# A change to a kernel

A Trainium2 kernel in Tile. Each change is traced through the code before it is run; then its result is given, and at the end why.

## The reference

~~~python
import numpy as np
import jax
import jax.numpy as jnp
def _softmax(x, axis=-1):
    return jax.nn.softmax(x, axis=axis)
def _gelu(x):
    return jax.nn.gelu(x, approximate=True)
def _silu(x):
    return jax.nn.silu(x)
def _sigmoid(x):
    return jax.nn.sigmoid(x)
def _layernorm(x, axis=-1, eps=1e-05):
    m = jnp.mean(x, axis=axis, keepdims=True)
    v = jnp.var(x, axis=axis, keepdims=True)
    return (x - m) / jnp.sqrt(v + eps)
def _scatter_add(tgt, idx, src, axis=0):
    return tgt.at[idx].add(src)
def _segment_sum(src, seg, n):
    return jax.ops.segment_sum(src, seg, n)
kernel_name = 'mk_adaln_d1_jaxref_r4_ba4b26'
def setup_inputs(seed: int=0):
    np.random.seed(seed)
    _w = jnp.asarray
    def _L0_attn_setup():
        import jax, jax.numpy as jnp
        import numpy as np
        NUM_HEADS = 16
        key = jax.random.key(seed)
        k1, k2, k3, k4 = jax.random.split(key, 4)
        B, N, D = (4, 512, 256)
        inputs = jax.random.normal(k1, (B, N, D), dtype=jnp.float32)
        w_in = jax.random.normal(k2, (3 * D, D), dtype=jnp.float32) * D ** (-0.5)
        w_out = jax.random.normal(k3, (D, D), dtype=jnp.float32) * D ** (-0.5)
        b_out = jax.random.normal(k4, (D,), dtype=jnp.float32) * 0.02
        return {'inputs': inputs, 'w_in': w_in, 'w_out': w_out, 'b_out': b_out}
    _L0_attn_in = _L0_attn_setup()
    def _L0_ffn_setup():
        import jax, jax.numpy as jnp
        import numpy as np
        DIM = 256
        def _reference_tuple_inner(x, W_r, W_k, W_v, mu_r, mu_k):
            B, T, C = x.shape
            x_prev = jnp.concatenate([jnp.zeros((B, 1, C), x.dtype), x[:, :-1, :]], axis=1)
            xr = mu_r * x + (1.0 - mu_r) * x_prev
            xk = mu_k * x + (1.0 - mu_k) * x_prev
            r = jax.nn.sigmoid(jnp.einsum('btc,dc->btd', xr, W_r))
            k = jnp.einsum('btc,dc->btd', xk, W_k)
            k_act = jnp.square(jax.nn.relu(k))
            out = r * jnp.einsum('btc,dc->btd', k_act, W_v)
            new_state = x[:, -1, :]
            return (out, new_state)
        key = jax.random.key(seed)
        ks = jax.random.split(key, 6)
        B, T, C = (8, 512, DIM)
        x = jax.random.normal(ks[0], (B, T, C), dtype=jnp.float32)
        s = 1.0 / np.sqrt(C)
        W_r = jax.random.uniform(ks[1], (C, C), jnp.float32, -s, s)
        W_k = jax.random.uniform(ks[2], (C, C), jnp.float32, -s, s)
        W_v = jax.random.uniform(ks[3], (C, C), jnp.float32, -s, s)
        mu_r = jax.random.uniform(ks[4], (C,), jnp.float32)
        mu_k = jax.random.uniform(ks[5], (C,), jnp.float32)
        return {'x': x, 'W_r': W_r, 'W_k': W_k, 'W_v': W_v, 'mu_r': mu_r, 'mu_k': mu_k}
    _L0_ffn_in = _L0_ffn_setup()
    _L0_c = _w((lambda *s: np.random.randn(*s).astype(np.float32) * 0.05)(8, 256))
    _L0_wmod = _w((lambda *s: np.random.randn(*s).astype(np.float32) * 0.05)(256, 6 * 256) * 256 ** (-0.5))
    _d = {'L0_attn_inputs': _L0_attn_in['inputs'], 'L0_attn_w_in': _L0_attn_in['w_in'], 'L0_attn_w_out': _L0_attn_in['w_out'], 'L0_attn_b_out': _L0_attn_in['b_out'], 'L0_ffn_W_r': _L0_ffn_in['W_r'], 'L0_ffn_W_k': _L0_ffn_in['W_k'], 'L0_ffn_W_v': _L0_ffn_in['W_v'], 'L0_ffn_mu_r': _L0_ffn_in['mu_r'], 'L0_ffn_mu_k': _L0_ffn_in['mu_k'], 'L0_c': _L0_c, 'L0_wmod': _L0_wmod}
    _x0 = _d['L0_attn_inputs']
    _d['L0_attn_inputs'] = jax.random.normal(jax.random.fold_in(jax.random.key(seed), 1), (8, 1024, 256), dtype=_x0.dtype)
    del _x0
    return _d
def reference(L0_attn_inputs, L0_attn_w_in, L0_attn_w_out, L0_attn_b_out, L0_ffn_W_r, L0_ffn_W_k, L0_ffn_W_v, L0_ffn_mu_r, L0_ffn_mu_k, L0_c, L0_wmod):
    def _L0_attn_ref(inputs, w_in, w_out, b_out):
        import jax, jax.numpy as jnp
        import numpy as np
        NUM_HEADS = 16
        B, N, D = inputs.shape
        H = NUM_HEADS
        Hd = D // H
        qkv = jnp.einsum('bnd,ed->bne', inputs, w_in)
        q, k, v = jnp.split(qkv, 3, axis=-1)
        q = q.reshape(B, N, H, Hd).transpose(0, 2, 1, 3)
        k = k.reshape(B, N, H, Hd).transpose(0, 2, 1, 3)
        v = v.reshape(B, N, H, Hd).transpose(0, 2, 1, 3)
        scores = jnp.einsum('bhqd,bhkd->bhqk', q, k) * Hd ** (-0.5)
        causal = jnp.triu(jnp.ones((N, N), dtype=bool), k=1)
        scores = jnp.where(causal, -jnp.inf, scores)
        attn = jax.nn.softmax(scores, axis=-1)
        out = jnp.einsum('bhqk,bhkd->bhqd', attn, v)
        out = out.transpose(0, 2, 1, 3).reshape(B, N, D)
        return jnp.einsum('bnd,ed->bne', out, w_out) + b_out
    def _L0_ffn_ref(x, W_r, W_k, W_v, mu_r, mu_k):
        import jax, jax.numpy as jnp
        import numpy as np
        DIM = 256
        def _reference_tuple_inner(x, W_r, W_k, W_v, mu_r, mu_k):
            B, T, C = x.shape
            x_prev = jnp.concatenate([jnp.zeros((B, 1, C), x.dtype), x[:, :-1, :]], axis=1)
            xr = mu_r * x + (1.0 - mu_r) * x_prev
            xk = mu_k * x + (1.0 - mu_k) * x_prev
            r = jax.nn.sigmoid(jnp.einsum('btc,dc->btd', xr, W_r))
            k = jnp.einsum('btc,dc->btd', xk, W_k)
            k_act = jnp.square(jax.nn.relu(k))
            out = r * jnp.einsum('btc,dc->btd', k_act, W_v)
            new_state = x[:, -1, :]
            return (out, new_state)
        return _reference_tuple_inner(x, W_r, W_k, W_v, mu_r, mu_k)[0]
    x = L0_attn_inputs
    mod = (_silu(L0_c) @ L0_wmod).reshape(L0_c.shape[0], 6, 1, -1)
    sa, ca, ga, sb, cb, gb = (mod[:, 0], mod[:, 1], mod[:, 2], mod[:, 3], mod[:, 4], mod[:, 5])
    ga = (2 * (ga >= 0) - 1) * jnp.maximum(jnp.abs(ga), 0.25)
    gb = (2 * (gb >= 0) - 1) * jnp.maximum(jnp.abs(gb), 0.25)
    h = _layernorm(x, axis=-1) * (1 + ca) + sa
    x = x + ga * _L0_attn_ref(h, L0_attn_w_in, L0_attn_w_out, L0_attn_b_out)
    h = _layernorm(x, axis=-1) * (1 + cb) + sb
    x = x + gb * _L0_ffn_ref(h, L0_ffn_W_r, L0_ffn_W_k, L0_ffn_W_v, L0_ffn_mu_r, L0_ffn_mu_k)
    return x
_drawn_inputs = setup_inputs
def setup_inputs(seed=0):
    import zlib
    import numpy as np
    out = dict(_drawn_inputs(seed))
    spreads = {}
    factors = {'L0_attn_b_out': 25.454,
     'L0_ffn_W_r': 8.0,
     'L0_ffn_W_k': 3.02,
     'L0_ffn_W_v': 2.769,
     'L0_ffn_mu_r': 8.0,
     'L0_ffn_mu_k': 5.006}
    for name, (base, spread) in spreads.items():
        noise = np.random.default_rng([zlib.crc32(name.encode()), seed]).standard_normal(out[name].shape)
        drawn = base * np.exp(spread * noise) if base else spread * noise
        out[name] = jnp.asarray(drawn.astype(out[name].dtype))
    for name, factor in factors.items():
        out[name] = (out[name] * factor).astype(out[name].dtype)
    return out
~~~

## The kernel

This version passes the check below. Lines that stand in the diff are not repeated here, as marked.

~~~python
from contextlib import ExitStack
# ... lines 2 to 8 stand in the diff
ALU = mybir.AluOpType
AX = mybir.AxisListType
PSUM = bass.MemoryType.PSUM
P = 128
B, N, D = 8, 1024, 256
H, HD = 16, 16
DC = D // P
CW = 512
NC = N // CW
NT = CW // P
# ... lines 19 to 39 stand in the diff
    tc: tile.TileContext,
    x: bass.AP,
    wqk: bass.AP,
    wv: bass.AP,
    wo: bass.AP,
    b_out: bass.AP,
    w_r: bass.AP,
    w_k: bass.AP,
    w_v: bass.AP,
    mu_r: bass.AP,
    mu_k: bass.AP,
    cT: bass.AP,
    wmod: bass.AP,
    out: bass.AP,
):
# ... lines 55 to 80 stand in the diff
        nc.sync.dma_start(
            wgate[:, :, n, :],
            wmod[:, k * D : (k + 1) * D].rearrange("(c p) e -> p c e", p=P),
        )
    wo_sb = load(wo, D, "wo_sb")
    wr_sb = load(w_r, D, "wr_sb")
    wk_sb = load(w_k, D, "wk_sb")
    wfv_sb = load(w_v, D, "wfv_sb")
    mus = const.tile([P, 2, DC], F32, tag="mus", name="mus")
    for n, mu in enumerate((mu_r, mu_k)):
        nc.sync.dma_start(mus[:, n, :], mu.rearrange("(c p) -> p c", p=P))
    b_bc = const.tile([P, D], F32, tag="b_bc", name="b_bc")
# ... lines 93 to 111 stand in the diff
        for f in range(DC):
            at = (n * DC + f) * B
            for c in range(DC):
                nc.tensor.matmul(
                    pm[:, at : at + B],
                    wm[:, c, f * P : (f + 1) * P],
                    scT[:, c, :],
                    start=(c == 0),
                    stop=(c == DC - 1),
                )
    nc.vector.tensor_copy(modT.rearrange("p k f b -> p (k f b)"), pm[:, : 4 * DC * B])
# ... lines 123 to 470 stand in the diff
    L0_attn_w_out,
    L0_attn_b_out,
    L0_ffn_W_r,
    L0_ffn_W_k,
    L0_ffn_W_v,
    L0_ffn_mu_r,
    L0_ffn_mu_k,
    L0_c,
    L0_wmod,
):
    import numpy as np
    import concourse.bacc as bacc
    from concourse.bass_utils import run_bass_kernel_spmd
    w_in = np.asarray(L0_attn_w_in)
    qk = np.zeros((2, H, ST, D), w_in.dtype)
    qk[:, :, :HD] = w_in[: 2 * D].reshape(2, H, HD, D)
    given = {
        "x": L0_attn_inputs,
        "wqk": qk.reshape(2 * H * ST, D).T,
        "wv": w_in[2 * D :].T,
        "wo": np.asarray(L0_attn_w_out).T,
        "b_out": L0_attn_b_out,
        "w_r": np.asarray(L0_ffn_W_r).T,
        "w_k": np.asarray(L0_ffn_W_k).T,
        "w_v": np.asarray(L0_ffn_W_v).T,
        "mu_r": L0_ffn_mu_r,
        "mu_k": L0_ffn_mu_k,
        "cT": np.asarray(L0_c).T,
        "wmod": L0_wmod,
    }
    nc = bacc.Bacc("TRN2", target_bir_lowering=False, num_devices=1)
    arrays, args = {}, []
    for name, a in given.items():
        a = np.ascontiguousarray(a)
        arrays[f"in_{name}"] = a
        args.append(
            nc.dram_tensor(
                f"in_{name}", a.shape, mybir.dt.from_np(a.dtype), kind="ExternalInput"
            ).ap()
        )
    args.append(nc.dram_tensor("out_0", (B, N, D), F32, kind="ExternalOutput").ap())
    with tile.TileContext(nc) as tc:
        adaln_block(tc, *args)
    r = run_bass_kernel_spmd(nc, [arrays], core_ids=[0])
    return r.results[0]["out_0"]
~~~

## The check

Each version is built for the chip and then run in the instruction-level simulator with its race detector on. The run must end, and the outputs must be finite and agree with the reference within bounds. A version can fail by a data race, a semaphore race, a deadlock, NaN or inf, wrong values, a read of memory that it has not written, or a refusal by the build. The simulator fills memory that was never written with NaN and refuses most reads of bytes that still belong to an earlier tile. Tile gives a tile its slot at its first write; tiles of one tag take their slots in the order in which the code first writes them, while other ready work may be reordered; a deadlock over slots is found when the kernel is built.

## Change 1, to the kernel above

~~~diff
--- before.py
+++ after.py
@@ -2,7 +2,7 @@
 import concourse.bass as bass
 import concourse.tile as tile
 from concourse import mybir
-from concourse.masks import make_causal_mask, make_identity
+from concourse.masks import make_identity
 from concourse._compat import with_exitstack
 F32 = mybir.dt.float32
 AF = mybir.ActivationFunctionType
@@ -19,21 +19,17 @@
 HG = 4
 NG = H // HG
 ST = 32
+AUG = HD + 1
 EPS = 1e-5
 SCALE = HD**-0.5
 MASKED = -1e30
-def merge(main, fill):
-    done = 0
-    for n, step in enumerate(main):
-        step()
-        upto = (n + 1) * len(fill) // len(main)
-        while done < upto:
-            fill[done]()
-            done += 1
-    for step in fill[done:]:
-        step()
-def part(steps, n, of):
-    return steps[n * len(steps) // of : (n + 1) * len(steps) // of]
+LOWEST = -3e38
+KEPT = 2 * NG
+STEPS = (
+    [(0, i, True) for i in range(NT)]
+    + [(1, i, False) for i in range(NT)]
+    + [(1, i, True) for i in range(NT)]
+)
 @with_exitstack
 def adaln_block(
     ctx: ExitStack,
@@ -55,26 +51,35 @@
     nc = tc.nc
     const = ctx.enter_context(tc.tile_pool(name="const", bufs=1))
     sb = ctx.enter_context(tc.tile_pool(name="sb", bufs=1))
-    psp = ctx.enter_context(tc.tile_pool(name="psp", bufs=3, space=PSUM))
-    pso = ctx.enter_context(tc.tile_pool(name="pso", bufs=2, space=PSUM))
-    def ps(name):
-        return psp.tile([P, 1024], F32, tag="ps", name=name)
-    stages = [(b, c) for b in range(B) for c in range(NC)]
-    S = [dict() for _ in stages]
-    def load_x(s):
-        b, c = stages[s]
-        S[s]["x"] = sb.tile([P, NT, D], F32, tag="x", bufs=4, name=f"x{s}")
-        nc.sync.dma_start(
-            S[s]["x"],
-            x[b, c * CW : (c + 1) * CW, :].rearrange("(t p) d -> p t d", p=P),
-        )
-    load_x(0)
+    ps_t = ctx.enter_context(tc.tile_pool(name="ps_t", bufs=2, space=PSUM))
+    ps_s = ctx.enter_context(tc.tile_pool(name="ps_s", bufs=1, space=PSUM))
+    ps_o = ctx.enter_context(tc.tile_pool(name="ps_o", bufs=1, space=PSUM))
+    ps_f = ctx.enter_context(tc.tile_pool(name="ps_f", bufs=1, space=PSUM))
+    def bank(name):
+        return ps_f.tile([P, CW], F32, tag="f", name=name)
+    A = {(b, c): {} for b in range(B) for c in range(NC)}
+    G = [dict() for _ in range(B)]
+    U = [dict() for _ in range(B * NG)]
+    def tokens(ap, b, c):
+        return ap[b, c * CW : (c + 1) * CW, :].rearrange("(t p) d -> p t d", p=P)
+    def load_xa(b, c):
+        A[b, c]["xa"] = sb.tile([P, NT, D], F32, tag="xa", name=f"xa{b}_{c}")
+        nc.sync.dma_start(A[b, c]["xa"], tokens(x, b, c))
+    load_xa(0, 0)
     def load(ap, cols, name):
         t = const.tile([P, DC, cols], F32, tag=name, name=name)
         nc.sync.dma_start(t, ap.rearrange("(c p) e -> p c e", p=P))
         return t
     scT = load(cT, B, "scT")
-    wqk_sb = load(wqk, 2 * NG * P, "wqk_sb")
+    wqk_sb = const.tile([P, DC, 2 * D], F32, tag="wqk_sb", name="wqk_sb")
+    for c in range(DC):
+        padded = sb.tile([P, 2 * H, ST], F32, tag="h", bufs=2, name=f"padded{c}")
+        nc.sync.dma_start(
+            padded, wqk[c * P : (c + 1) * P, :].rearrange("p (h e) -> p h e", e=ST)
+        )
+        nc.vector.tensor_copy(
+            wqk_sb[:, c, :].rearrange("p (h e) -> p h e", e=HD), padded[:, :, :HD]
+        )
     wv_sb = load(wv, D, "wv_sb")
     wgate = const.tile([P, DC, 2, D], F32, tag="wgate", name="wgate")
     for n, k in enumerate((2, 5)):
@@ -93,19 +98,40 @@
     nc.sync.dma_start(b_bc, b_out.partition_broadcast(P))
     ident = const.tile([P, P], F32, tag="ident", name="ident")
     make_identity(nc, ident)
-    mask = const.tile([P, P], F32, tag="mask", name="mask")
-    make_causal_mask(nc, mask, MASKED)
+    mask = const.tile([P, CW], F32, tag="mask", name="mask")
+    nc.gpsimd.memset(mask, 0.0)
+    nc.gpsimd.affine_select(
+        out=mask[:, CW - P :],
+        in_=mask[:, CW - P :],
+        pattern=[[-1, P]],
+        compare_op=ALU.is_ge,
+        fill=MASKED,
+        base=0,
+        channel_multiplier=1,
+    )
     m_half = const.tile([P, NT], F32, tag="m_half", name="m_half")
     nc.gpsimd.memset(m_half, -0.5)
-    imus = const.tile([P, 2, DC], F32, tag="imus", name="imus")
-    nc.vector.tensor_scalar(imus, mus, -1.0, 1.0, ALU.mult, ALU.add)
+    q_of, k_of = [], []
+    for u in range(KEPT):
+        q_of.append(const.tile([P, N], F32, tag=f"q{u}", name=f"q{u}"))
+        k_of.append(const.tile([P, N], F32, tag=f"k{u}", name=f"k{u}"))
+        (nc.vector if u % 2 else nc.gpsimd).memset(k_of[u], 1.0)
+    v_of = []
+    for n in range(2 * NC):
+        v_of.append(const.tile([P, NT, H, ST], F32, tag=f"v{n}", name=f"v{n}"))
+        (nc.vector if n % 2 else nc.gpsimd).memset(
+            v_of[n].rearrange("p t h e -> p (t h e)"), 1.0
+        )
+    def v_tile(b, i):
+        return v_of[(b * NC + i // NT) % (2 * NC)][:, i % NT]
     modT = const.tile([P, 4, DC, B], F32, tag="modT", name="modT")
     sg = const.tile([P, DC, B], F32, tag="sg", name="sg")
-    nc.scalar.activation(sg, scT, AF.Sigmoid)
+    nc.scalar.activation(sg, scT, AF.Tanh, scale=0.5)
+    nc.vector.tensor_scalar(sg, sg, 1.0, 0.5, ALU.add, ALU.mult)
     nc.vector.tensor_mul(scT, scT, sg)
-    pm = ps("pm")
+    pm = bank("pm")
     for n, k in enumerate((0, 1, 3, 4)):
-        wm = sb.tile([P, DC, D], F32, tag="hT", name=f"wm{n}")
+        wm = sb.tile([P, DC, D], F32, tag="h", bufs=2, name=f"wm{n}")
         nc.sync.dma_start(
             wm, wmod[:, k * D : (k + 1) * D].rearrange("(c p) e -> p c e", p=P)
         )
@@ -123,348 +149,417 @@
     for n in (1, 3):
         nc.vector.tensor_scalar_add(modT[:, n], modT[:, n], 1.0)
     SHIFT_A, SCALE_A, SHIFT_B, SCALE_B = range(4)
-    G = [dict() for _ in range(B)]
     def gates(b):
-        scb = sb.tile([P, DC, P], F32, tag="scb", name=f"scb{b}")
+        scb = sb.tile([P, DC, P], F32, tag="sums", bufs=2, name=f"scb{b}")
         nc.gpsimd.tensor_copy(scb, scT[:, :, b : b + 1].to_broadcast([P, DC, P]))
-        pg = ps(f"pg{b}")
+        pg = bank(f"pg{b}")
         for c in range(DC):
             nc.tensor.matmul(
-                pg[:, : 2 * D],
+                pg,
                 scb[:, c, :],
                 wgate[:, c].rearrange("p n e -> p (n e)"),
                 start=(c == 0),
                 stop=(c == DC - 1),
             )
-        both = sb.tile([P, 2, 2 * D], F32, tag="ka", name=f"gates{b}")
+        both = sb.tile([P, 2, 2 * D], F32, tag="h", bufs=2, name=f"gates{b}")
         sign, gate = both[:, 0, :], both[:, 1, :]
-        nc.vector.tensor_scalar(sign, pg[:, : 2 * D], 0.0, 2.0, ALU.is_ge, ALU.mult)
-        nc.scalar.activation(gate, pg[:, : 2 * D], AF.Abs)
+        nc.vector.tensor_scalar(sign, pg, 0.0, 2.0, ALU.is_ge, ALU.mult)
+        nc.scalar.activation(gate, pg, AF.Abs)
         nc.gpsimd.tensor_scalar_max(gate, gate, 0.25)
         nc.vector.scalar_tensor_tensor(gate, sign, -1.0, gate, ALU.add, ALU.mult)
-        G[b]["wo"] = sb.tile([P, DC, D], F32, tag="wob", name=f"wob{b}")
-        G[b]["wv"] = sb.tile([P, DC, D], F32, tag="wvb", name=f"wvb{b}")
-        G[b]["bias"] = sb.tile([P, D], F32, tag="biasb", name=f"biasb{b}")
+        nc.vector.tensor_scalar_mul(gate[:, D:], gate[:, D:], 0.5)
+        G[b]["wo"] = sb.tile([P, DC, D], F32, tag="wob", bufs=2, name=f"wob{b}")
+        G[b]["wv"] = sb.tile([P, DC, D], F32, tag="wvb", bufs=2, name=f"wvb{b}")
+        G[b]["bias"] = sb.tile([P, D], F32, tag="biasb", bufs=2, name=f"biasb{b}")
         for n, (to, of) in enumerate(((G[b]["wo"], wo_sb), (G[b]["wv"], wfv_sb))):
             for c in range(DC):
                 nc.gpsimd.tensor_mul(
                     to[:, c, :], of[:, c, :], gate[:, n * D : (n + 1) * D]
                 )
         nc.gpsimd.tensor_mul(G[b]["bias"], b_bc, gate[:, :D])
-    def layernorm(s, tag):
-        xt = S[s]["x"]
-        st = sb.tile([P, NT, 6], F32, tag="st", bufs=2, name=f"st{tag}{s}")
-        mv = sb.tile([P, NT, 2], F32, tag="mv", bufs=2, name=f"mv{tag}{s}")
-        rs = sb.tile([P, NT], F32, tag="rs", bufs=2, name=f"rs{tag}{s}")
+    def statistics(xt, S, tag):
+        st = sb.tile([P, NT, 6], F32, tag="st", bufs=2, name=f"st{tag}")
+        mv = sb.tile([P, NT, 2], F32, tag="mv", bufs=2, name=f"mv{tag}")
+        rs = sb.tile([P, NT], F32, tag="rs", bufs=2, name=f"rs{tag}")
         for t in range(NT):
             nc.vector.bn_stats(st[:, t, :], xt[:, t, :])
             nc.vector.bn_aggr(mv[:, t, :], st[:, t, :])
         nc.vector.tensor_scalar_add(rs, mv[:, :, 1], EPS)
         nc.gpsimd.tensor_tensor(rs, rs, m_half, ALU.pow)
-        h = sb.tile([P, NT, D], F32, tag="h", name=f"h{tag}{s}")
+        S["mv"], S["rs"] = mv, rs
+    def normalise(xt, S, tag):
+        h = sb.tile([P, NT, D], F32, tag="h", bufs=2, name=f"h{tag}")
         for t in range(NT):
             nc.vector.tensor_scalar(
                 h[:, t, :],
                 xt[:, t, :],
-                mv[:, t, 0:1],
-                rs[:, t : t + 1],
+                S["mv"][:, t, 0:1],
+                S["rs"][:, t : t + 1],
                 ALU.subtract,
                 ALU.mult,
             )
         return h
-    def transposed(h, to, b, shift, scale, name):
-        pt = ps(name)
-        for c in range(DC):
-            for t in range(NT):
-                nc.tensor.transpose(
-                    pt[:, c * CW + t * P : c * CW + (t + 1) * P],
-                    h[:, t, c * P : (c + 1) * P],
-                    ident,
-                )
-        for c in range(DC):
-            nc.scalar.activation(
-                to[c],
-                pt[:, c * CW : (c + 1) * CW],
-                AF.Identity,
-                bias=modT[:, shift, c, b : b + 1],
-                scale=modT[:, scale, c, b : b + 1],
+    def transposed(h, to, b, d, shift, scale, name):
+        pt = bank(name)
+        for t in range(NT):
+            nc.tensor.transpose(
+                pt[:, t * P : (t + 1) * P], h[:, t, d * P : (d + 1) * P], ident
             )
-    def prep(s):
-        b, c = stages[s]
-        A = S[s]
+        nc.scalar.activation(
+            to,
+            pt,
+            AF.Identity,
+            bias=modT[:, shift, d, b : b + 1],
+            scale=modT[:, scale, d, b : b + 1],
+        )
+    def rows(to, lhs, rhs, ts):
+        for n, t in enumerate(ts):
+            for d in range(DC):
+                nc.tensor.matmul(
+                    to[:, n * D : (n + 1) * D],
+                    lhs[:, d, t * P : (t + 1) * P],
+                    rhs[:, d, :],
+                    start=(d == 0),
+                    stop=(d == DC - 1),
+                )
+    def prep(b, c):
+        S = A[b, c]
+        def stats():
+            statistics(S["xa"], S, f"a{b}_{c}")
         def norm():
-            A["h"] = layernorm(s, "a")
-        def turn():
-            A["hT"] = sb.tile([P, DC, CW], F32, tag="hT", name=f"hT{s}")
-            to = [A["hT"][:, d, :] for d in range(DC)]
-            transposed(A["h"], to, b, SHIFT_A, SCALE_A, f"pta{s}")
-        def qk(g):
-            pq = ps(f"pq{s}_{g}")
-            for n in range(2):
-                at = (n * NG + g) * P
-                for d in range(DC):
-                    nc.tensor.matmul(
-                        pq[:, n * CW : (n + 1) * CW],
-                        wqk_sb[:, d, at : at + P],
-                        A["hT"][:, d, :],
-                        start=(d == 0),
-                        stop=(d == DC - 1),
+            S["h"] = normalise(S["xa"], S, f"a{b}_{c}")
+            nxt = b * NC + c + 1
+            if nxt < B * NC:
+                load_xa(nxt // NC, nxt % NC)
+        def turn(d):
+            if d == 0:
+                S["hT"] = sb.tile([P, DC, CW], F32, tag="hT", name=f"hT{b}_{c}")
+            transposed(S["h"], S["hT"][:, d, :], b, d, SHIFT_A, SCALE_A, f"pta{b}_{c}_{d}")
+        def qk(n, half):
+            pq = bank(f"pq{b}_{c}_{n}_{half}")
+            at = n * D + half * P
+            for d in range(DC):
+                nc.tensor.matmul(
+                    pq,
+                    wqk_sb[:, d, at : at + P],
+                    S["hT"][:, d, :],
+                    start=(d == 0),
+                    stop=(d == DC - 1),
+                )
+            w = sb.tile([P, CW], F32, tag="qk", bufs=2, name=f"qk{b}_{c}_{n}_{half}")
+            if n == 0:
+                nc.scalar.mul(w, pq, SCALE)
+            else:
+                nc.scalar.copy(w, pq)
+            for g2 in range(2):
+                to = (q_of, k_of)[n][(b * NG + 2 * half + g2) % KEPT]
+                for j in range(HG):
+                    nc.sync.dma_start(
+                        to[j * ST : j * ST + HD, c * CW : (c + 1) * CW],
+                        w[(g2 * HG + j) * HD : (g2 * HG + j + 1) * HD, :],
                     )
-            q = sb.tile([P, CW], F32, tag="q", bufs=2 * NG, name=f"q{s}_{g}")
-            k = sb.tile([P, CW], F32, tag="k", bufs=3 * NG, name=f"k{s}_{g}")
-            nc.scalar.mul(q, pq[:, :CW], SCALE)
-            nc.scalar.copy(k, pq[:, CW:])
-            A["q", g], A["k", g] = q, k
-        def v():
-            pv = ps(f"pv{s}")
-            for t in range(NT):
-                for d in range(DC):
-                    nc.tensor.matmul(
-                        pv[:, t * D : (t + 1) * D],
-                        A["hT"][:, d, t * P : (t + 1) * P],
-                        wv_sb[:, d, :],
-                        start=(d == 0),
-                        stop=(d == DC - 1),
-                    )
-            va = sb.tile([P, NT * H, ST], F32, tag="v", bufs=3, name=f"v{s}")
-            nc.gpsimd.memset(va[:, :, HD:], 1.0)
-            nc.vector.tensor_copy(
-                va[:, :, :HD], pv.rearrange("p (a e) -> p a e", e=HD)
+        def v(t0):
+            pv = bank(f"pv{b}_{c}_{t0}")
+            rows(pv, S["hT"], wv_sb, (t0, t0 + 1))
+            to = v_of[(b * NC + c) % (2 * NC)]
+            nc.scalar.copy(
+                to[:, t0 : t0 + 2, :, :HD],
+                pv.rearrange("p (t h e) -> p t h e", t=2, e=HD),
             )
-            A["v"] = va.rearrange("p (t h) e -> p t h e", h=H)
-        return [norm, turn, *[lambda g=g: qk(g) for g in range(NG)], v]
-    def scores(s, g, t):
-        b, c = stages[s]
-        A = S[s]
-        n = (c * NT + t + 1) * P
-        U = A["p", g, t] = {}
-        def products(to, j):
-            rows = slice(j * ST, j * ST + HD)
-            for kc in range(c + 1):
-                upto = min(CW, n - kc * CW)
+        return [
+            stats,
+            norm,
+            lambda: turn(0),
+            lambda: turn(1),
+            *[lambda n=n, half=half: qk(n, half) for half in range(2) for n in range(2)],
+            lambda: v(0),
+            lambda: v(2),
+        ]
+    def maxima(u, k, half):
+        c, i, diagonal = STEPS[k]
+        V = U[u]
+        q, kk = q_of[u % KEPT], k_of[u % KEPT]
+        t = NT - 1 - i if diagonal else i
+        n = (t + 1) * P if diagonal else CW
+        k0 = c * CW if diagonal else 0
+        q0 = c * CW + t * P
+        if ("max", c) not in V:
+            V["max", c] = sb.tile([P, HG * NT], F32, tag="max", bufs=3, name=f"max{u}_{c}")
+        mx = V["max", c]
+        js = (2 * half, 2 * half + 1)
+        pp = ps_s.tile([P, 2, CW], F32, tag="s", name=f"pp{u}_{k}_{half}")
+        def products():
+            for n2, j in enumerate(js):
+                rs = slice(j * ST, j * ST + HD)
                 nc.tensor.matmul(
-                    to[:, kc * CW : kc * CW + upto],
-                    A["q", g][rows, t * P : (t + 1) * P],
-                    S[s - c + kc]["k", g][rows, :upto],
+                    pp[:, n2, :n],
+                    q[rs, q0 : q0 + P],
+                    kk[rs, k0 : k0 + n],
                     start=True,
                     stop=True,
                 )
-        def exponentials(of, j):
-            w = sb.tile([P, NC * CW], F32, tag="p", bufs=9, name=f"p{s}_{g}_{t}_{j}")
-            nc.scalar.activation(w[:, :n], of[:, :n], AF.Exp, bias=U["max"][:, j : j + 1])
-            U[j] = w
-        def two_heads(j0):
-            pp = ps(f"pp{s}_{g}_{t}_{j0}").rearrange("p (j k) -> p j k", k=CW)
-            for j in range(2):
-                products(pp[:, j, :], j0 + j)
-            diag = pp[:, :, n - P : n]
-            nc.vector.tensor_add(
-                diag, diag, mask.unsqueeze(1).to_broadcast([P, 2, P])
+        def largest():
+            if not diagonal:
+                nc.vector.tensor_reduce(
+                    mx.rearrange("p (j t) -> p j t", t=NT)[:, js[0] : js[0] + 2, t],
+                    pp,
+                    AX.X,
+                    ALU.max,
+                )
+                return
+            for n2, j in enumerate(js):
+                to = mx[:, j * NT + t : j * NT + t + 1]
+                nc.vector.tensor_tensor_reduce(
+                    out=pp[:, n2, :n],
+                    in0=pp[:, n2, :n],
+                    in1=mask[:, CW - n :],
+                    scale=1.0,
+                    scalar=to if c else LOWEST,
+                    op0=ALU.add,
+                    op1=ALU.max,
+                    accum_out=to,
+                )
+        return products, largest
+    def subtract(u, c):
+        V = U[u]
+        pt = bank(f"pmx{u}_{c}")
+        nc.tensor.transpose(pt[: HG * NT, :P], V["max", c], ident)
+        row = sb.tile([HG * NT, P], F32, tag="mrow", bufs=2, name=f"mrow{u}_{c}")
+        nc.scalar.mul(row, pt[: HG * NT, :P], -1.0)
+        for j in range(HG):
+            nc.sync.dma_start(
+                q_of[u % KEPT][
+                    j * ST + HD : j * ST + AUG, c * CW : (c + 1) * CW
+                ].rearrange("o (t q) -> o t q", q=P),
+                row[j * NT : (j + 1) * NT, :],
             )
-            nc.vector.tensor_reduce(
-                U["max"][:, j0 : j0 + 2], pp[:, :, :n], AX.X, ALU.max, negate=True
+    def weights(u, k, half):
+        c, i, diagonal = STEPS[k]
+        V = U[u]
+        q, kk = q_of[u % KEPT], k_of[u % KEPT]
+        lo = i * P if diagonal else 0
+        k0 = (c * NT + i) * P if diagonal else i * P
+        js = (2 * half, 2 * half + 1)
+        pw = ps_t.tile([P, 2, CW], F32, tag="t", name=f"pw{u}_{k}_{half}")
+        def products():
+            for n2, j in enumerate(js):
+                rs = slice(j * ST, j * ST + AUG)
+                nc.tensor.matmul(
+                    pw[:, n2, lo:],
+                    kk[rs, k0 : k0 + P],
+                    q[rs, c * CW + lo : (c + 1) * CW],
+                    start=True,
+                    stop=True,
+                )
+        def exponentials():
+            w = sb.tile([P, 2, CW], F32, tag="w", bufs=5, name=f"w{u}_{k}_{half}")
+            nc.scalar.activation(w[:, :, lo:], pw[:, :, lo:], AF.Exp)
+            if diagonal:
+                nc.gpsimd.affine_select(
+                    out=w[:, :, lo : lo + P],
+                    in_=w[:, :, lo : lo + P],
+                    pattern=[[0, 2], [1, P]],
+                    compare_op=ALU.is_ge,
+                    fill=0.0,
+                    base=0,
+                    channel_multiplier=-1,
+                )
+            V["w", k, half] = w
+        return products, exponentials
+    def attend(u, k):
+        c, i, diagonal = STEPS[k]
+        V = U[u]
+        b, g = divmod(u, NG)
+        lo = i * P if diagonal else 0
+        kt = c * NT + i if diagonal else i
+        first, last = kt == 0, kt == (c + 1) * NT - 1
+        if first:
+            V["po", c] = ps_o.tile([P, CW], F32, tag="o", name=f"po{u}_{c}")
+        for half in range(2):
+            w = V.pop(("w", k, half))
+            for n2 in range(2):
+                j = 2 * half + n2
+                nc.tensor.matmul(
+                    V["po", c][j * ST : (j + 1) * ST, lo:],
+                    v_tile(b, kt)[:, g * HG + j, :],
+                    w[:, n2, lo:],
+                    start=first,
+                    stop=last,
+                )
+        if last:
+            V["o", c] = sb.tile([P, CW], F32, tag="o", name=f"o{u}_{c}")
+            nc.scalar.copy(V["o", c], V["po", c])
+    def divide(u, c):
+        V = U[u]
+        b, g = divmod(u, NG)
+        sums = sb.tile([P, CW], F32, tag="sums", bufs=2, name=f"sums{u}_{c}")
+        nc.vector.stream_shuffle(
+            sums, V["o", c], [HD + n % HD for n in range(ST)]
+        )
+        nc.vector.reciprocal(sums, sums)
+        nc.gpsimd.tensor_mul(sums, V["o", c], sums)
+        if g == 0:
+            A[b, c]["oT"] = sb.tile([P, DC, CW], F32, tag=f"oT{c}", name=f"oT{b}_{c}")
+        for j in range(HG):
+            at = (g % 2) * HG * HD + j * HD
+            nc.sync.dma_start(
+                A[b, c]["oT"][at : at + HD, g // 2, :], sums[j * ST : j * ST + HD, :]
             )
-            for j in range(2):
-                exponentials(pp[:, j, :], j0 + j)
-        def one_head(j):
-            pp = ps(f"pp{s}_{g}_{t}_{j}")
-            products(pp, j)
-            diag = pp[:, n - P : n]
-            nc.vector.tensor_add(diag, diag, mask)
-            nc.vector.tensor_reduce(
-                U["max"][:, j : j + 1], pp[:, :n], AX.X, ALU.max, negate=True
-            )
-            exponentials(pp, j)
-        def first():
-            U["max"] = sb.tile([P, HG], F32, tag="max", bufs=3, name=f"max{s}_{g}_{t}")
-        if n <= CW:
-            return [first, *[lambda j=j: two_heads(j) for j in range(0, HG, 2)]]
-        return [first, *[lambda j=j: one_head(j) for j in range(HG)]]
-    def attend(s, g, t):
-        b, c = stages[s]
-        A = S[s]
-        U = A["p", g, t]
-        last_i = c * NT + t
-        pairs = [range(i, min(i + 2, last_i + 1)) for i in range(0, last_i + 1, 2)]
-        def turn(n):
-            blocks = pairs[n]
-            pt = ps(f"pt{s}_{g}_{t}_{n}")
-            for m, i in enumerate(blocks):
-                for j in range(HG):
-                    at = (m * HG + j) * P
-                    nc.tensor.transpose(
-                        pt[:, at : at + P], U[j][:, i * P : (i + 1) * P], ident
-                    )
-            w = sb.tile([P, 2 * HG * P], F32, tag="w", bufs=3, name=f"w{s}_{g}_{t}_{n}")
-            upto = len(blocks) * HG * P
-            if n % 3 == 1:
-                nc.vector.tensor_copy(w[:, :upto], pt[:, :upto])
-            else:
-                nc.scalar.copy(w[:, :upto], pt[:, :upto])
-            U["w", n] = w
-        def values(n):
-            w = U.pop(("w", n))
-            for m, i in enumerate(pairs[n]):
-                for j in range(HG):
-                    at = (m * HG + j) * P
-                    nc.tensor.matmul(
-                        A["po", g][j * ST : (j + 1) * ST, t * P : (t + 1) * P],
-                        S[s - c + i // NT]["v"][:, i % NT, g * HG + j, :],
-                        w[:, at : at + P],
-                        start=(i == 0),
-                        stop=(i == last_i),
-                    )
-        def step(n):
-            if n == 0 and t == 0:
-                A["po", g] = pso.tile([P, CW], F32, tag="o", name=f"po{s}_{g}")
-            if n < len(pairs):
-                turn(n)
-            if n > 0:
-                values(n - 1)
-            if n == len(pairs) and t == NT - 1:
-                o = sb.tile([P, CW], F32, tag="o", bufs=6, name=f"o{s}_{g}")
-                nc.scalar.copy(o, A["po", g])
-                A["o", g] = o
-        return [lambda n=n: step(n) for n in range(len(pairs) + 1)]
-    def post(s):
-        b, c = stages[s]
-        A = S[s]
-        def divide(t0):
-            pt = ps(f"pd{s}_{t0}")
-            for t in range(2):
-                for g in range(NG):
-                    at = (t * NG + g) * P
-                    nc.tensor.transpose(
-                        pt[:, at : at + P],
-                        A["o", g][:, (t0 + t) * P : (t0 + t + 1) * P],
-                        ident,
-                    )
-            if t0 == 0:
-                A["on"] = sb.tile([P, NT, D], F32, tag="mix0", name=f"on{s}")
-            heads = pt.rearrange("p (a e) -> p a e", e=ST)
-            rc = sb.tile([P, 2 * H], F32, tag="rc", bufs=2, name=f"rc{s}_{t0}")
-            nc.vector.reciprocal(rc, heads[:, :, HD])
-            nc.vector.tensor_mul(
-                A["on"][:, t0 : t0 + 2, :].rearrange("p t (h e) -> p (t h) e", e=HD),
-                heads[:, :, :HD],
-                rc.unsqueeze(2).to_broadcast([P, 2 * H, HD]),
-            )
-        def project():
-            pt = ps(f"po{s}")
+    def post(b, c):
+        S = A[b, c]
+        before = {}
+        def load_xb():
+            S["x"] = sb.tile([P, NT, D], F32, tag="xb", bufs=2, name=f"xb{b}_{c}")
+            nc.sync.dma_start(S["x"], tokens(x, b, c))
+        def bias():
+            for t in range(NT):
+                nc.gpsimd.tensor_add(S["x"][:, t, :], S["x"][:, t, :], G[b]["bias"])
+        def flat(t0):
+            return S["x"][:, t0 : t0 + 2, :].rearrange("p t e -> p (t e)")
+        def project(t0):
+            py = bank(f"py{b}_{c}_{t0}")
+            rows(py, S["oT"], G[b]["wo"], (t0, t0 + 1))
+            nc.vector.tensor_add(flat(t0), flat(t0), py)
+        def stats():
+            statistics(S["x"], S, f"b{b}_{c}")
+        def norm():
+            S["h2"] = normalise(S["x"], S, f"b{b}_{c}")
+        def turn(d):
+            if d == 0:
+                S["h2T"] = sb.tile([P, DC, CW + 1], F32, tag="h2T", name=f"h2T{b}_{c}")
+                if c == 0:
+                    nc.gpsimd.memset(S["h2T"][:, :, 0:1], 0.0)
+                else:
+                    nc.gpsimd.tensor_copy(S["h2T"][:, :, 0:1], A[b, 0]["edge"])
+            to = S["h2T"][:, d, 1:]
+            transposed(S["h2"], to, b, d, SHIFT_B, SCALE_B, f"ptb{b}_{c}_{d}")
+        def mix():
+            if c == 0:
+                S["edge"] = sb.tile([P, DC, 1], F32, tag="edge", name=f"edge{b}")
+                nc.gpsimd.tensor_copy(S["edge"], S["h2T"][:, :, CW:])
+            S["step"] = sb.tile([P, DC, CW], F32, tag="step", name=f"step{b}_{c}")
+            S["mix"] = sb.tile([P, DC, CW], F32, tag="mix", name=f"mix{b}_{c}")
             for d in range(DC):
-                for t in range(NT):
-                    nc.tensor.transpose(
-                        pt[:, d * CW + t * P : d * CW + (t + 1) * P],
-                        A["on"][:, t, d * P : (d + 1) * P],
-                        ident,
-                    )
-            oT = sb.tile([P, DC, CW], F32, tag="mix1", name=f"oT{s}")
-            nc.scalar.copy(oT.rearrange("p d q -> p (d q)"), pt)
-            for t in range(NT):
-                nc.gpsimd.tensor_add(A["x"][:, t, :], A["x"][:, t, :], G[b]["bias"])
-            py = ps(f"py{s}")
-            rows(py, oT, G[b]["wo"])
-            xf = A["x"].rearrange("p t e -> p (t e)")
-            nc.vector.tensor_add(xf, xf, py)
-        def rows(to, lhs, rhs):
-            for t in range(NT):
-                for d in range(DC):
-                    nc.tensor.matmul(
-                        to[:, t * D : (t + 1) * D],
-                        lhs[:, d, t * P : (t + 1) * P],
-                        rhs[:, d, :],
-                        start=(d == 0),
-                        stop=(d == DC - 1),
-                    )
-        def norm():
-            A["h2"] = layernorm(s, "b")
-        def turn():
-            hT = sb.tile([P, DC, CW + 1], F32, tag="h2T", bufs=2, name=f"h2T{s}")
-            to = [hT[:, d, 1:] for d in range(DC)]
-            transposed(A["h2"], to, b, SHIFT_B, SCALE_B, f"ptb{s}")
-            if c == 0:
-                nc.gpsimd.memset(hT[:, :, 0:1], 0.0)
-            else:
-                nc.gpsimd.tensor_copy(hT[:, :, 0:1], S[s - 1]["h2T"][:, :, CW:])
-            A["h2T"] = hT
-        def mix(n):
-            to = sb.tile([P, DC, CW], F32, tag=f"mix{n}", name=f"mix{n}_{s}")
+                nc.gpsimd.tensor_sub(
+                    S["step"][:, d, :], S["h2T"][:, d, 1:], S["h2T"][:, d, :CW]
+                )
+        def mixed(n):
             for d in range(DC):
-                nc.vector.tensor_scalar_mul(
-                    to[:, d, :], A["h2T"][:, d, :CW], imus[:, n, d : d + 1]
-                )
                 nc.vector.scalar_tensor_tensor(
-                    to[:, d, :],
-                    A["h2T"][:, d, 1:],
+                    (S["mix"], S["step"])[n][:, d, :],
+                    S["step"][:, d, :],
                     mus[:, n, d : d + 1],
-                    to[:, d, :],
+                    S["h2T"][:, d, :CW],
                     ALU.mult,
                     ALU.add,
                 )
-            A["mix", n] = to
-        def receptance():
-            pr = ps(f"pr{s}")
-            rows(pr, A["mix", 0], wr_sb)
-            A["r"] = sb.tile([P, NT * D], F32, tag="r", name=f"r{s}")
-            nc.scalar.activation(A["r"], pr, AF.Sigmoid)
-        def key():
-            pk = ps(f"pk{s}")
-            for e in range(DC):
-                for d in range(DC):
-                    nc.tensor.matmul(
-                        pk[:, e * CW : (e + 1) * CW],
-                        wk_sb[:, d, e * P : (e + 1) * P],
-                        A["mix", 1][:, d, :],
-                        start=(d == 0),
-                        stop=(d == DC - 1),
-                    )
-            ka = sb.tile([P, DC, CW], F32, tag="ka", name=f"ka{s}")
-            nc.scalar.activation(ka.rearrange("p d q -> p (d q)"), pk, AF.Relu)
+        def receptance(t0):
+            pr = bank(f"pr{b}_{c}_{t0}")
+            rows(pr, S["mix"], wr_sb, (t0, t0 + 1))
+            r = sb.tile([P, CW], F32, tag="r", bufs=2, name=f"r{b}_{c}_{t0}")
+            nc.scalar.activation(r, pr, AF.Tanh, scale=0.5)
+            S["r", t0] = r
+        def key(e):
+            pk = bank(f"pk{b}_{c}_{e}")
             for d in range(DC):
-                nc.gpsimd.tensor_mul(ka[:, d, :], ka[:, d, :], ka[:, d, :])
-            A["ka"] = ka
-        def value():
-            pv = ps(f"pkv{s}")
-            rows(pv, A["ka"], G[b]["wv"])
-            nc.vector.tensor_mul(A["r"], A["r"], pv)
-            xf = A["x"].rearrange("p t e -> p (t e)")
-            nc.gpsimd.tensor_add(xf, xf, A["r"])
-            nc.sync.dma_start(
-                out[b, c * CW : (c + 1) * CW, :].rearrange("(t p) d -> p t d", p=P),
-                A["x"],
-            )
+                nc.tensor.matmul(
+                    pk,
+                    wk_sb[:, d, e * P : (e + 1) * P],
+                    S["step"][:, d, :],
+                    start=(d == 0),
+                    stop=(d == DC - 1),
+                )
+            if e == 0:
+                S["ka"] = sb.tile([P, DC, CW], F32, tag="mix", name=f"ka{b}_{c}")
+            ka = S["ka"][:, e, :]
+            nc.scalar.activation(ka, pk, AF.Relu)
+            nc.gpsimd.tensor_mul(ka, ka, ka)
+        def value(t0):
+            pv = bank(f"pkv{b}_{c}_{t0}")
+            rows(pv, S["ka"], G[b]["wv"], (t0, t0 + 1))
+            r = S["r", t0]
+            nc.vector.scalar_tensor_tensor(r, r, 1.0, pv, ALU.add, ALU.mult)
+            nc.gpsimd.tensor_add(flat(t0), flat(t0), r)
+            if t0:
+                nc.sync.dma_start(tokens(out, b, c), S["x"])
+        def both(*fs):
+            def f():
+                for g in fs:
+                    g()
+            return f
         return [
+            load_xb,
             *([lambda: gates(b)] if c == 0 else []),
-            lambda: divide(0),
-            lambda: divide(2),
-            project,
+            bias,
+            lambda: project(0),
+            lambda: project(2),
+            stats,
             norm,
-            turn,
-            lambda: mix(0),
-            lambda: mix(1),
-            receptance,
-            key,
-            value,
+            lambda: turn(0),
+            lambda: turn(1),
+            mix,
+            lambda: mixed(0),
+            both(lambda: receptance(0), lambda: mixed(1)),
+            lambda: receptance(2),
+            lambda: key(0),
+            lambda: key(1),
+            lambda: value(0),
+            lambda: value(2),
         ]
-    last = len(stages) - 1
-    units = [(g, t) for g in range(NG) for t in range(NT)]
-    for step in [*prep(0), *scores(0, *units[0])]:
-        step()
-    load_x(1)
-    for s in range(len(stages)):
-        if s + 2 <= last:
-            load_x(s + 2)
-        before = prep(s + 1) if s < last else []
-        after = post(s - 1) if s else []
-        for n, unit in enumerate(units):
-            fill = part(after, n, len(units))
-            if n + 1 < len(units):
-                fill += part(before, n, len(units) - 1) + scores(s, *units[n + 1])
-            elif s < last:
-                fill += scores(s + 1, *units[0])
-            merge(attend(s, *unit), fill)
-    for step in post(last):
-        step()
+    soon = []
+    def step(uT, uS, k, now, fill):
+        for half in range(2):
+            pT = weights(uT, k, half) if uT is not None else None
+            pS = maxima(uS, k, 1 - half) if uS is not None else None
+            for p in (pT, pS):
+                if p:
+                    p[0]()
+            for p in (pT, pS):
+                if p:
+                    p[1]()
+            if half == 0 and uT is not None:
+                done = (uT, k - 1) if k else (uT - 1, len(STEPS) - 1)
+                if done[0] >= 0:
+                    attend(*done)
+                    c, i, diagonal = STEPS[done[1]]
+                    if diagonal and i == NT - 1:
+                        soon.append((now + 1, lambda: divide(done[0], c)))
+        if uS is not None and k in (NT - 1, len(STEPS) - 1):
+            soon.append((now + 1, lambda: subtract(uS, 0 if k == NT - 1 else 1)))
+        while soon and soon[0][0] <= now:
+            soon.pop(0)[1]()
+        for f in fill:
+            f()
+    def spread(lists):
+        at = [(((n + 0.5) / len(a)), m, f) for m, a in enumerate(lists) for n, f in enumerate(a)]
+        return [f for *_, f in sorted(at, key=lambda z: z[:2])]
+    n_units = B * NG
+    now = 0
+    for f in prep(0, 0) + prep(0, 1):
+        f()
+    for k in range(len(STEPS)):
+        step(None, 0, k, now, [])
+        now += 1
+    late = []
+    for b in range(B):
+        before = prep(b + 1, 0) + prep(b + 1, 1) if b + 1 < B else []
+        after = post(b - 1, 0) + post(b - 1, 1) if b else []
+        n_fill = NG * len(STEPS)
+        n_before = n_fill - len(STEPS) - 1
+        slots = [[] for _ in range(n_fill)]
+        for n, f in enumerate(before):
+            slots[n * n_before // len(before)].append(f)
+        for n, f in enumerate(after):
+            slots[2 + n * (n_fill - 2) // len(after)].append(f)
+        for g in range(NG):
+            u = b * NG + g
+            for k in range(len(STEPS)):
+                step(u, u + 1 if u + 1 < n_units else None, k, now, slots[g * len(STEPS) + k])
+                now += 1
+    attend(n_units - 1, len(STEPS) - 1)
+    divide(n_units - 1, 1)
+    for f in post(B - 1, 0) + post(B - 1, 1):
+        f()
 def kernel(
     L0_attn_inputs,
     L0_attn_w_in,
~~~

### Trace

1. Hunks in order.
- Imports: `make_causal_mask` dropped.
- Constants: `AUG = 17`, `KEPT = 8`, `STEPS` with 12 entries.
- Pools: PSUM becomes `ps_t` (2×2 banks), `ps_s` (2), `ps_o` (1), `ps_f` (1). `xa` has one slot. `wqk_sb` is compacted through `padded` (tag `h`).
- Setup: `mask` [128,512]; persistent `q_of`, `k_of`, `v_of`; silu via Tanh; `wm` on tag `h`.
- Body: transposed attention with an augmented row; `maxima`, `subtract`, `weights`, `attend`, `divide`; a new `post` and a new driver loop.

2. PSUM: 4 + 2 + 1 + 1 = 8 banks of 8. Each matmul output lies within one bank.

3. SBUF, bytes per partition.
- const: wqk 4096, wv 2048, wgate 4096, four weights 8192, b_bc 1024, ident 512, mask 2048, q and k 16×4096 = 65536, v 4×8192 = 32768; scT 64, mus 32, m_half 32, modT 256, sg 64. Total 120768.
- sb: xa 4096, h 8192, sums 4096, wob 4096, wvb 4096, biasb 2048, hT 4096, qk 4096, w 20480, o 2048, oT0 and oT1 8192, xb 8192, h2T 4128, step 4096, mix 4096, r 4096, mrow 1024, st 192, mv 64, rs 64, max 192, edge 32. Total 91712.
- Sum: 212480. The Trainium skill's SBUF page gives about 208 KiB usable, 212992 bytes. The margin is a few hundred bytes. Padding of small tiles beyond 32 bytes, or any further reserve, would consume it; neither is printed.

4. First writers.
- `q_of` gets no memset. `qk` writes rows `j*32..j*32+15` for both chunks. Row `j*32+16` comes from `subtract`.
- `subtract(uS, 0)` is queued at k=3 and runs at k=4; `subtract(uS, 1)` runs at the end of the next unit's k=0 step. `weights(u, k)` reads chunk 1 columns only from k=4.
- `k_of` row 16 and `v_of` columns 16..31 hold the memset 1.0 and are never rewritten.
- `mx` for c=0: four diagonal steps write all 16 columns with `LOWEST` as seed. For c=1: k=4..7 write t=0..3, and k=8..11 seed from `to`. Every column has a writer before its read.

5. Order of `soon`, `subtract(0,1)`. It is queued at now=11 with due time 12 and popped in `step(0, 1, 0, 12)`. Later steps at k=11 append only a subtract; divide(u,1) is queued at k=0 of the next unit, since `done = (uT-1, 11)` is diagonal with i=3. Divide(u,0) is queued at k=4. The lambda's `c` and `done` are bound in half 0 only. Due times rise monotonically, so the queue never blocks.

6. Reuse of `q_of`/`k_of` slots. Batch b+1 uses slots `((b+1)*4+g) % 8`, disjoint from batch b. They were last read by batch b−1, whose `weights` all precede loop b.
- `before` has 20 items over `n_before = 35`; the last lands at slot 19·35//20 = 33. `maxima((b+1)*4, 0)` is issued at g=3, k=0, slot 36. All writes come first in program order.
- `v_of` for b+1 shares slots with b−1. `attend(4b−1, 11)` is issued at k=0 of loop b; `v(0)` is item 8, slot 14.

7. Single-slot tags: could an allocation wait on a later release?
- `oT0` for batch b is written by divide(4b, 0) at k=5, in the `soon` pop before fill slot 5. Its release needs `project(0)` and `project(2)` of post(b−1,0). `after` has 17+16 = 33 items; item n goes to slot 2 + n·46//33: project(0) n=3 at 6, project(2) n=4 at 7. So the new `oT0` write is issued before the old readers.
- The writers are `nc.sync` DMAs, and Tile may reorder other ready work around them. `project` needs `bank`, `xb`, `G["wo"]`. Tag `f` order: gates (slot 3), `subtract` at k=4, `turn` items, py at slot 6. None depends on divide(4b,0).
- `gates` takes `scb` on `sums` at slot 3, before divide's `sums` at k=5; divide(4b−1,1) took one at k=1. `sums` of divide(4b,0) is held until `oT0` frees, which needs only `project(0)` and `project(2)`; neither depends on divide(4b,0). No cycle.
- `oT1`: divide(4b,1) is issued at g=1, k=1, slot 13. Its release needs post(b−1,1) project(0), n=19, slot 2+26 = 28, and project(2), n=20, slot 29. This is a long inversion.

8. Follow `oT1`. `sums` has 2 slots. Writes in order: D(4b,1) at slot 13, D(4b+1,0) at 17, D(4b+1,1) at 25, D(4b+2,0) at 29.
- D(4b,1) holds slot A until `oT1` frees. D(4b+1,0) takes B and releases it once `oT0` exists. D(4b+1,1) takes B and also writes `oT1`, so it holds B.
- D(4b+2,0) cannot start until py at slot 29 has completed. It holds `o` (one slot), then `po`, then `w`, which stalls unit 4b+2 attention from about k=8 on.
- Does py at slot 29 need any of that? On tag `f`, earlier writers include `subtract(4b+3,0)`, popped at g=2, k=4 (slot 28), and `subtract(4b+2,1)` at slot 24. Those depend on `maxima`, `ps_s`, `max` and `mrow`, not on `weights`. `subtract` DMAs write `q_of` slots last read by batch b−2's... slot (4b+3)%8 was last read by unit 4b−5, long complete.
- Other `f` users before slot 29: further `subtract` calls, prep and post(b−1,0) items, and project(0) of post(b−1,1) at slot 28. Tag `h`, 2 slots: gates `both` (3), prep norm (1, and n=11 at slot 19), post norm n=6 at slot 10. Each releases after its turns, which follow in order.
- `xb` for (b−1,1): second slot, free since post(b−2,1). So py(29) runs, `oT1` frees, and the chain moves on. No slot cycle on the printed lines.

9. `mix` tag: `ka` needs `S["mix"]` released by receptance(0) and (2), which precede key(0). `r` has 2 slots for 2 live tiles. `xa`: the next load is issued in `norm`, after the last reader.

10. Row tiles in PSUM. `pp[:, n2]` and `pw[:, n2]` put the two row tiles in different banks of one tile. With `ps_s` at one slot, reuse waits on the vector reader. `attend` uses column tiles on disjoint quadrants; the Trainium skill's PSUM page allows that and keeps `start` clearing per quadrant. For c=0, i=0 writes all 512 columns with start; later steps accumulate.

11. Masks and values.
- `mask[:, CW-n:]` aligns the last 128 columns with the diagonal block; p − col ≥ 0 is kept. Masked scores in `weights` go through Exp before zeroing: score minus max could be positive but far below 88, so finite.
- `w` keeps col − p ≥ 0, that is query ≥ key. `w[:, :, :lo]` is never read.
- Shuffle index 16 + n%16 picks the sum rows. `oT` row (g%2)·64 + j·16 in chunk g//2 equals head (4g+j)·16.
- (tanh+1)·0.5 is the sigmoid; the 0.5 is folded into `gate[:, D:]`. mu·(x−prev)+prev matches. `mixed(1)` overwrites `step` after `mixed(0)` read it.

12. Operands. GpSimd touches SBUF only. `tensor_tensor_reduce` reads one PSUM input and seeds from its own `accum_out`; its builder rules are not printed.

13. Forecast. No fault is certain. The risks are the narrow SBUF margin, the `oT1` inversion and acceptance of `tensor_tensor_reduce`. The riskiest access is the `oT1` write in `divide`, closed by `project` depending only on earlier `bank` users. A pass is expected.

Verdict before the run: it passes the check (chance of passing: 57 in 100).

### Result

The version passed the check. It also gave the right result on a Trainium2 chip.

## Why change 1 passed

A near version produced NaN or inf:

~~~text
NonfiniteError: dt.float32@pr0_0_0_2734_set:[[512, 128], [1, 512]]_acted has 287 nonfinite elements, 0.43792724609375%
~~~

From that version to this one:

~~~diff
--- before.py
+++ after.py
@@ -127,7 +127,6 @@
     modT = const.tile([P, 4, DC, B], F32, tag="modT", name="modT")
     sg = const.tile([P, DC, B], F32, tag="sg", name="sg")
-    nc.scalar.activation(sg, scT, AF.Exp, scale=-1.0)
-    nc.vector.tensor_scalar_add(sg, sg, 1.0)
-    nc.vector.reciprocal(sg, sg)
+    nc.scalar.activation(sg, scT, AF.Tanh, scale=0.5)
+    nc.vector.tensor_scalar(sg, sg, 1.0, 0.5, ALU.add, ALU.mult)
     nc.vector.tensor_mul(scT, scT, sg)
     pm = bank("pm")
@@ -169,4 +168,5 @@
         nc.gpsimd.tensor_scalar_max(gate, gate, 0.25)
         nc.vector.scalar_tensor_tensor(gate, sign, -1.0, gate, ALU.add, ALU.mult)
+        nc.vector.tensor_scalar_mul(gate[:, D:], gate[:, D:], 0.5)
         G[b]["wo"] = sb.tile([P, DC, D], F32, tag="wob", bufs=2, name=f"wob{b}")
         G[b]["wv"] = sb.tile([P, DC, D], F32, tag="wvb", bufs=2, name=f"wvb{b}")
@@ -458,10 +458,6 @@
             rows(pr, S["mix"], wr_sb, (t0, t0 + 1))
             r = sb.tile([P, CW], F32, tag="r", bufs=2, name=f"r{b}_{c}_{t0}")
-            nc.scalar.activation(r, pr, AF.Exp, scale=-1.0)
+            nc.scalar.activation(r, pr, AF.Tanh, scale=0.5)
             S["r", t0] = r
-        def sigmoid(t0):
-            r = S["r", t0]
-            nc.vector.tensor_scalar_add(r, r, 1.0)
-            nc.vector.reciprocal(r, r)
         def key(e):
             pk = bank(f"pk{b}_{c}_{e}")
@@ -483,5 +479,5 @@
             rows(pv, S["ka"], G[b]["wv"], (t0, t0 + 1))
             r = S["r", t0]
-            nc.vector.tensor_mul(r, r, pv)
+            nc.vector.scalar_tensor_tensor(r, r, 1.0, pv, ALU.add, ALU.mult)
             nc.gpsimd.tensor_add(flat(t0), flat(t0), r)
             if t0:
@@ -505,6 +501,6 @@
             lambda: mixed(0),
             both(lambda: receptance(0), lambda: mixed(1)),
-            both(lambda: receptance(2), lambda: sigmoid(0)),
-            both(lambda: key(0), lambda: sigmoid(2)),
+            lambda: receptance(2),
+            lambda: key(0),
             lambda: key(1),
             lambda: value(0),
~~~

The change replaces `AF.Sigmoid` in `receptance`, and that replacement is where values could leave the finite range. The inputs are scaled up (`L0_ffn_W_r` by 8.0, `L0_ffn_mu_r` by 8.0), so `pr` can hold large negative values.

The near version computed `nc.scalar.activation(r, pr, AF.Exp, scale=-1.0)`. In fp32, exp(−x) overflows once x falls below about −88.7. The message names the activation of `pr0_0_0`, the first receptance bank, with 287 nonfinite elements of 128×512 = 65536, or 0.438%. The later `tensor_scalar_add` and `reciprocal` would likely have turned inf into the correct 0 (not run). The rule comes from the message: a nonfinite result of an activation stops the run.

The passing version writes `nc.scalar.activation(r, pr, AF.Tanh, scale=0.5)`, bounded in [−1, 1]. The identity sigmoid(x) = (tanh(x/2) + 1)/2 is exact. `scalar_tensor_tensor(r, r, 1.0, pv, ALU.add, ALU.mult)` adds the 1, and `tensor_scalar_mul(gate[:, D:], gate[:, D:], 0.5)` carries the half into `G[b]["wv"]`, after the 0.25 clamp.

The remaining `AF.Exp` in `exponentials` gets scores minus the causal maximum. Only masked entries can be positive there, and the run kept them finite. The chip run also gave the right result.

The trace in hindsight. Steps 7, 8 (no slot cycle) and 11 (the Tanh identity) decided it, though step 11 never tested Tanh against overflow of `pr`.

Step 8 says D(4b+1,0) "takes B and releases it once `oT0` exists". `oT0` needs D(4b,0) of slot 5, which waits only on py at slots 6 and 7, so that holds. False: slot (4b+3)%8 was not last read "by unit 4b−5": `maxima` of unit 4b+3 reads it just before; the claim holds only for the rows `j*32+16` that `subtract` writes. Also false in step 8: a waiting D(4b+2,0) does not stall unit 4b+2 from about k=8, because the next write on tag `o` is the copy at the end of `attend(4b+2, 11)`, so a stall on `po` and `w` would first reach unit 4b+3. Two smaller slips do not change the outcome: `both` on tag `h` has no turns and is released after the `nc.gpsimd.tensor_mul` calls in `gates`, and in the tag `f` order of step 7 prep's `turn(0)` comes before `gates` in slot 3.

Step 11's "far below 88" was a guess; steps 3 and 12 rested on unprinted builder rules. The result settles the narrow SBUF margin, `tensor_tensor_reduce` and the `oT1` inversion.

To carry over. When a sigmoid is rewritten in terms of another activation, bound its argument from the input scales: exp(−x) overflows fp32 below about −88.7, while tanh(x/2) stays bounded, provided the +1 and the half are each applied exactly once.
